# Cross-attention with positional bias, followed by a routed feed-forward block

A Trainium2 kernel in raw Bass, and a series of changes to it. Each change is traced through the code, then its result is given.

The kernel runs three phases, `project`, `attend` and `blend`, each with its own program for SP, Pool, DVE, ACT and PE. Products in `project` use float32r operands split in two: ACT copies the high half, DVE or Pool subtracts it from the source to get the low half, and PE adds the three products named in `PASSES` in one PSUM bank. `project` walks eight batches over four banks of `ps_j`, and for batch 0 `first_keys` takes the key weights, staged in `xn`, chunk by chunk. `attend` covers the 32 head-group and batch pairs in eight rounds of sixteen steps, with later stages lagging by one to three steps, and `blend` does the feed-forward and routing. Semaphore counts order the engines, and those in `Ahead` and `Kept` outlive a phase so that loads and stores can cross its end.

## The inputs

The reference program's inputs, by name, type and shape:

~~~text
x: float32 [8, 512, 512]
ctx_1024: float32 [8, 512, 512]
fside_1x16xSxS2_0: float32 [1, 16, 512, 512]
mask_Bx1xSxS2_ik1: int32 [8, 1, 512, 512]
L0_xattn_Wq: float32 [512, 512]
L0_xattn_bq: float32 [512]
L0_xattn_Wk: float32 [512, 512]
L0_xattn_bk: float32 [512]
L0_xattn_Wv: float32 [512, 512]
L0_xattn_bv: float32 [512]
L0_xattn_Wo: float32 [512, 512]
L0_xattn_bo: float32 [512]
L0_ffn_W1: float32 [2048, 512]
L0_ffn_W2: float32 [512, 2048]
L0_ffn_ln_g: float32 [512]
L0_ffn_ln_b: float32 [512]
L0_ffn_router_W: float32 [256, 512]
L0_ffn_router_b: float32 [256]
L0_ffn_raw_U: float32 [256, 512]
L0_ffn_raw_V: float32 [256, 512]
L0_ffn_gamma: float32 [1, 1, 512]
~~~

## The kernel

This version passes the check below. Parts that the changes do not touch are left out, as marked.

~~~python
from contextlib import ExitStack
import concourse.bass as bass
from concourse import mybir
P = 128
F32 = mybir.dt.float32
F32R = mybir.dt.float32r
I32 = mybir.dt.int32
ALU = mybir.AluOpType
ACT = mybir.ActivationFunctionType
AX_X = mybir.AxisListType.X
PASSES = ((0, 0), (0, 1), (1, 0))
B, S, D, H = 8, 512, 512, 16
DK = D // H
NT = S // P
NC = D // P
HG = P // DK
FF = 2048
NF = FF // P
NB = 256
NL = NB // P
LN_EPS = 1e-5
UNIT_EPS = 1e-6
TAU = 10.0
MASKED = 1.0e9
QSCALE = -1.0 / float(DK) ** 0.5
def build(nc, x, ctxT, bias, mask, WqT, bq, WkT, bk, WvT, bv, WoT, bo, W1T, W2T,
          ln_g, ln_b, rWT, rb, rawU, rawV, gamma, out):
    q_d, k_d = (nc.dram_tensor(n, (NC * B, P, S), F32, kind="Internal").ap() for n in ("q_d", "k_d"))
    v_d = nc.dram_tensor("v_d", (NC * B, S, P), F32, kind="Internal").ap()
    pos_d = nc.dram_tensor("pos_d", (B, S, S), F32, kind="Internal").ap()
    att_d = nc.dram_tensor("att_d", (NC * B, P, S), F32, kind="Internal").ap()
    wo_d = nc.dram_tensor("wo_d", (2, P, NC * D), F32, kind="Internal").ap()
    wf_d = nc.dram_tensor("wf_d", (NF, P, 4, D), F32, kind="Internal").ap()
    with ExitStack() as top:
        ident = top.enter_context(nc.sbuf_tensor("ident", [P, P], F32))
        ones = top.enter_context(nc.sbuf_tensor("ones", [P, P], F32))
        neg_half = top.enter_context(nc.sbuf_tensor("neg_half", [P, NT], F32))
# ... lines 38 to 43 left out
class Ahead:
    def __init__(self, nc, stack):
        def sb(name, shape):
            return stack.enter_context(nc.sbuf_tensor("h_" + name, shape, F32))
# ... lines 48 to 50 left out
        self.qk_in = [stack.enter_context(nc.semaphore(f"h_qk_in{n}")) for n in range(NT)]
        self.bias_in = [stack.enter_context(nc.semaphore(f"h_bias_in{n}")) for n in range(NT)]
        self.pos_in, self.q_out, self.wf_out = (
            stack.enter_context(nc.semaphore("h_" + n)) for n in ("pos_in", "q_out", "wf_out"))
class Kept:
    def __init__(self, nc, stack):
        def sb(name, shape, dt=F32):
            return stack.enter_context(nc.sbuf_tensor("k_" + name, shape, dt))
# ... lines 59 to 62 left out
        self.wo_in, self.lat_in, self.bo_in, self.x_in, self.att_in, self.xb_done = (
            stack.enter_context(nc.semaphore("k_" + n))
            for n in ("wo_in", "lat_in", "bo_in", "x_in", "att_in", "xb_done"))
        self.y_out = [stack.enter_context(nc.semaphore(f"k_y_out{n}")) for n in range(2)]
def tokens(ap):
    return ap.rearrange("(t p) n -> p t n", p=P)
def need(eng, semaphore, count):
    if not isinstance(count, int) or count > 0:
        eng.wait_ge(semaphore, count)
def gate(eng, passed):
    eng.sem_inc(passed, 1)
# ... lines 74 to 83 left out
def project(nc, ident, ones, neg_half, x, ctxT, mask, WqT, bq, WkT, bk, WvT, bv, W1T, W2T,
            q_d, k_d, v_d, pos_d, wf_d, bias, WoT, wo_d, ahead):
    NPJ = 3 * NC
    NPB = 4
    with ExitStack() as ctx:
        def sb(name, shape, dt=F32):
            return ctx.enter_context(nc.sbuf_tensor("p_" + name, shape, dt))
        def sem(name):
            return ctx.enter_context(nc.semaphore("p_" + name))
# ... lines 93 to 117 left out
        ps_t = ctx.enter_context(nc.psum_tensor("p_ps_t", [P, NC, S], F32))
        ps_j = ctx.enter_context(nc.psum_tensor("p_ps_j", [P, NPB, D], F32))
# ... lines 120 to 139 left out
        K_AT, V_AT, Q_AT = 0, NC, NC + NT
        NVQ = NT + NC
        staging = ((2, m_raw[:, :, :].bitcast(F32), vw_in, WvT), (0, pos[:, :, :], qw_in, WqT))
        def walk(eng, body):
            for b in range(B):
                body(b, b < B - 1)
        block = ctx.enter_context(nc.Block())
        @block.sync
        def _(sp):
# ... lines 149 to 177 left out
            def load_ahead(part):
# ... lines 179 to 186 left out
                else:
                    for n in (2 * part - 2, 2 * part - 1):
                        sp.dma_start(ahead.q[:, n, :], q_d[n]).then_inc(ahead.qk_in[n], 16)
                        sp.dma_start(ahead.k[:, n, :], k_d[n]).then_inc(ahead.qk_in[n], 16)
            def body(b, more):
                if b > 0:
                    sp.wait_ge(wf_low, b)
                    load_ff(b)
                if b >= B - 3:
                    load_ahead(b - (B - 3))
                if more:
                    need(sp, cT_low, b)
                    if b == 0:
                        sp.wait_ge(piece_low, 2 * NC)
                    load_c(b + 1)
                    sp.wait_ge(xn_done, NT * (b + 1))
                    load_x(b + 1)
                sp.wait_ge(k_done, NC * (b + 1))
                store_qk(b, k_s, k_d, k_out)
                sp.wait_ge(pos_done, b + 1)
                sp.dma_start(tokens(pos_d[b]), pos[:, :, :]).then_inc(pos_out, 16)
                if more:
                    load_m(b + 1)
                if b == 0:
                    sp.wait_ge(wo_low, 1)
                    store_wo()
                    load_ff(b)
                sp.wait_ge(bank_free, NPB + NVQ * b + NT)
                for c in range(NC):
                    sp.dma_start(tokens(v_d[B * c + b]), v_s[:, :, c * P:(c + 1) * P]).then_inc(v_out, 16)
                if more:
                    sp.wait_ge(bank_free, NPB + NVQ * (b + 1))
                    store_qk(b, q_s, q_d, q_out)
                else:
                    for c in range(NC):
                        if c == NC // 2:
                            sp.wait_ge(wf_low, b + 1)
                            store_ff(b)
                        sp.wait_ge(bank_free, NPB + NVQ * b + NT + c + 1)
                        sp.dma_start(q_d[B * c + b], q_s[:, c, :]).then_inc(q_out, 16)
                if more:
                    sp.wait_ge(wf_low, b + 1)
                    store_ff(b)
            for c in range(NC):
                sp.dma_start(xn[:, c, :], tokens(WkT)[:, c, :]).then_inc(piece_in[c], 16)
                sp.dma_start(c_raw[:, c, :], tokens(ctxT[0])[:, c, :]).then_inc(piece_in[c], 16)
                if c == 1:
                    load_x(0)
            sp.dma_start(bq_c[:, :], bq).then_inc(small_in, 16)
            sp.dma_start(bk_c[:, :], bk).then_inc(small_in, 16)
            sp.dma_start(bv_r[:, :], bv.rearrange("(a n) -> a n", a=1).broadcast_to([P, D])).then_inc(small_in, 16)
            load_weight(0)
            load_weight(1)
# ... lines 240 to 247 left out
        def _(pool):
            pool.memset(ident[:, :], 0.0).then_inc(consts_zeroed, 1)
            pool.memset(ones[:, :], 1.0).then_inc(consts_made, 1)
            pool.memset(neg_half[:, :], -0.5).then_inc(consts_made, 1)
            pool.wait_ge(consts_zeroed, 1)
            pool.affine_select(out=ident[:, :], in_=ident[:, :], compare_op=ALU.not_equal, fill=1.0, base=0,
                               pattern=[[-1, P]], channel_multiplier=1).then_inc(consts_made, 1)
            pool.wait_ge(consts_made, 3)
            def root(b):
                pool.wait_ge(var_done, b + 1)
                pool.tensor_tensor(out=rstd[:, :], in0=var_e[:, :], in1=neg_half[:, :], op=ALU.pow) \
                    .then_inc(rstd_done, 1)
            def body(b, more):
                if b != 1:
                    root(b)
                if b == 0:
                    pool.wait_ge(wo_high, 1)
                    pool.tensor_tensor(out=wf_l[:, :, :, :], in0=wf[:, :, :, :], in1=wf_h[:, :, :, :].bitcast(F32),
                                       op=ALU.subtract).then_inc(wo_low, 1)
                    root(1)
                pool.wait_ge(wf_high, b + 1)
                if b == 0:
                    pool.wait_ge(wo_out, 32)
                pool.tensor_tensor(out=wf_l[:, :, :, :], in0=wf[:, :, :, :], in1=wf_h[:, :, :, :].bitcast(F32),
                                   op=ALU.subtract).then_inc(wf_low, 1)
            walk(pool, body)
        @block.vector
        def _(dve):
            dve.sem_inc(bank_free, NPB)
            def pieces(first, end):
                for c in range(first, end):
                    dve.wait_ge(piece_high, 2 * c + 1)
                    dve.tensor_tensor(out=w_l[1][:, c, :], in0=xn[:, c, :], in1=w_h[1][:, c, :].bitcast(F32),
                                      op=ALU.subtract).then_inc(piece_low, 1)
                    dve.wait_ge(piece_high, 2 * c + 2)
                    dve.tensor_tensor(out=cT_l[:, c, :], in0=c_raw[:, c, :], in1=cT_h[:, c, :].bitcast(F32),
                                      op=ALU.subtract).then_inc(piece_low, 1)
            def weight_low(k):
                n, raw, _, _ = staging[k]
                dve.wait_ge(w_high, k + 1)
                dve.tensor_tensor(out=w_l[n][:, :, :], in0=raw, in1=w_h[n][:, :, :].bitcast(F32),
                                  op=ALU.subtract).then_inc(w_low, 1)
            def context_low(b):
                dve.wait_ge(cT_high, b)
                dve.tensor_tensor(out=cT_l[:, :, :], in0=c_raw[:, :, :], in1=cT_h[:, :, :].bitcast(F32),
                                  op=ALU.subtract).then_inc(cT_low, 1)
            def body(b, more):
                dve.wait_ge(x_in, 16 * b + 16)
# ... lines 296 to 300 left out
                    dve.bn_aggr(mv[:, t, :], stats[:, t, :]).then_inc(mv_done, 1)
                dve.wait_ge(mv_done, NT * (b + 1))
                dve.tensor_scalar(var_e[:, :], mv[:, :, 1], LN_EPS, None, ALU.add).then_inc(var_done, 1)
                if b == 0:
                    pieces(NC // 2, NC)
                dve.wait_ge(rstd_done, b + 1)
                if b == 0:
                    dve.wait_ge(piece_low, 2 * NC)
                for t in range(NT):
                    dve.tensor_scalar(xn[:, t, :], x_raw[:, t, :], mv[:, t, 0:1], rstd[:, t:t + 1],
                                      ALU.subtract, ALU.mult).then_inc(xn_done, 1)
                if b == 0:
                    weight_low(0)
                for c in range(NC):
                    dve.wait_ge(xT_high, NC * b + c + 1)
                    dve.tensor_tensor(out=xT_l[:, c, :], in0=ps_t[:, c, :], in1=xT_h[:, c, :].bitcast(F32),
                                      op=ALU.subtract).then_inc(xT_low, 1)
                if b == 0:
                    weight_low(1)
# ... lines 320 to 332 left out
                for t in range(NT):
                    n = V_AT + t
                    dve.wait_ge(projected, NPJ * b + n + 1)
                    if t == 0:
                        dve.wait_ge(v_out, 16 * NC * (b + 1))
                        if b == 0:
                            dve.wait_ge(small_in, 48)
                    dve.tensor_tensor(out=v_s[:, t, :], in0=ps_j[:, n % NPB, :], in1=bv_r[:, :], op=ALU.add) \
                        .then_inc(bank_free, 1)
                if more:
                    context_low(b + 1)
                dve.wait_ge(fac_row_done, b + 1)
                for c in range(NC):
                    n = Q_AT + c
                    dve.wait_ge(projected, NPJ * b + n + 1)
                    if c == 0:
                        dve.wait_ge(q_out, 16 * (b + 1))
                    dve.scalar_tensor_tensor(out=q_s[:, c, :], in0=ps_j[:, n % NPB, :], scalar=bq_c[:, c:c + 1],
                                             in1=fac_row[:, :], op0=ALU.add, op1=ALU.mult) \
                        .then_inc(bank_free, 1)
            pieces(0, NC // 2)
            dve.wait_ge(consts_made, 3)
            dve.tensor_copy(ones_r[:, :], ones[:, :]).then_inc(diag_done, 1)
            walk(dve, body)
        @block.scalar
        def _(act):
            def weight_high(k):
                n, raw, loaded, _ = staging[k]
                act.wait_ge(loaded, 16)
                act.activation(w_h[n][:, :, :], raw, ACT.Copy).then_inc(w_high, 1)
            def context_high(b):
                act.wait_ge(c_in, 16 * b)
                act.activation(cT_h[:, :, :], c_raw[:, :, :], ACT.Copy).then_inc(cT_high, 1)
            def body(b, more):
                if b == 0:
                    weight_high(0)
                act.wait_ge(k_out, 16 * (b + 1))
                for c in range(NC):
                    n = K_AT + c
                    act.wait_ge(projected, NPJ * b + n + 1)
                    act.activation(k_s[:, c, :], ps_j[:, n % NPB, :], ACT.Identity, bias=bk_c[:, c:c + 1]) \
                        .then_inc(k_done, 1)
                for c in range(NC):
                    act.wait_ge(x_turned, NC * b + c + 1)
                    act.activation(xT_h[:, c, :], ps_t[:, c, :], ACT.Copy).then_inc(xT_high, 1)
                if b == 0:
                    weight_high(1)
                    act.wait_ge(wo_in, 16)
                    act.activation(wf_h[:, :, :, :], wf[:, :, :, :], ACT.Copy).then_inc(wo_high, 1)
                if more:
                    act.wait_ge(projected, NPJ * b + V_AT + NT)
                    context_high(b + 1)
                act.wait_ge(fac_turned, b + 1)
                act.activation(fac_row[:, :], ps_t[:, 0, :], ACT.Copy, scale=QSCALE).then_inc(fac_row_done, 1)
                act.wait_ge(wf_in, 64 * (b + 1))
                act.wait_ge(wf_out, 64 * (b + 1))
                act.wait_ge(wo_out, 32)
                act.activation(wf_h[:, :, :, :], wf[:, :, :, :], ACT.Copy).then_inc(wf_high, 1)
            for c in range(NC):
                act.wait_ge(piece_in[c], 32)
                act.activation(w_h[1][:, c, :], xn[:, c, :], ACT.Copy).then_inc(piece_high, 1)
                act.activation(cT_h[:, c, :], c_raw[:, c, :], ACT.Copy).then_inc(piece_high, 1)
            act.wait_ge(small_in, 48)
            walk(act, body)
        @block.tensor
        def _(pe):
            pe.wait_ge(consts_made, 3)
            for _ in range(8):
                pe.matmul(ps_t[:, 0, 0:P], ones[:, :], ident[:, :], start=True, stop=True)
            def first_keys():
                for k in range(NC):
                    for f, (m, n) in enumerate(PASSES):
                        if m + n == 0:
                            pe.wait_ge(piece_high, 2 * k + 2)
                        else:
                            pe.wait_ge(piece_low, 2 * k + (1 if m else 2))
                        for c in range(NC):
                            if k == 0 and f == 0:
                                pe.wait_ge(bank_free, c + 1)
                            last = pe.matmul(ps_j[:, c, :], (w_h[1], w_l[1])[m][:, k, c * P:(c + 1) * P],
                                             (cT_h, cT_l)[n][:, k, :], start=k == 0 and f == 0,
                                             stop=k == NC - 1 and f == len(PASSES) - 1)
                            if k == NC - 1 and f == len(PASSES) - 1:
                                last.then_inc(projected, 1)
            def body(b, more):
                def product(n, pairs):
                    if n < V_AT:
                        pe.wait_ge(bank_free, NVQ * b + n + 1)
                    elif n < Q_AT:
                        pe.wait_ge(k_done, NC * b + n - V_AT + 1)
                    else:
                        pe.wait_ge(bank_free, NPB + NVQ * b + n - Q_AT + 1)
                    for k, (w, m) in enumerate(pairs):
                        last = pe.matmul(ps_j[:, n % NPB, :], w, m, start=k == 0, stop=k == len(pairs) - 1)
                    last.then_inc(projected, 1)
                def features(w, a, c):
                    cs = slice(c * P, (c + 1) * P)
                    return [(w[m][:, k, cs], a[n][:, k, :]) for k in range(NC) for m, n in PASSES]
                need(pe, cT_low, b)
                if b == 0:
                    first_keys()
                else:
                    for c in range(NC):
                        product(K_AT + c, features((w_h[1], w_l[1]), (cT_h, cT_l), c))
                pe.wait_ge(xn_done, NT * (b + 1))
                for c in range(NC):
                    if c == 0:
                        need(pe, fac_row_done, b)
                    for t in range(NT):
                        last = pe.transpose(ps_t[:, c, t * P:(t + 1) * P], xn[:, t, c * P:(c + 1) * P],
                                            ident[:, :])
                    last.then_inc(x_turned, 1)
                pe.wait_ge(w_low, 1)
                for t in range(NT):
                    ts = slice(t * P, (t + 1) * P)
                    product(V_AT + t, [(a[:, k, ts], w[:, k, :]) for k in range(NC)
                                       for a, w in ((cT_h, w_h[2]), (cT_h, w_l[2]), (cT_l, w_h[2]))])
                pe.wait_ge(diag_done, NT * (b + 1) + 1)
                pe.wait_ge(xT_low, NC * b + 1)
                pe.matmul(ps_t[:, 0, :], ones_r[:, :], fac_diag[:, :, :].rearrange("p t n -> p (t n)"),
                          start=True, stop=True).then_inc(fac_turned, 1)
                pe.wait_ge(w_low, 2)
                pe.wait_ge(xT_low, NC * (b + 1))
                for c in range(NC):
                    product(Q_AT + c, features((w_h[0], w_l[0]), (xT_h, xT_l), c))
            walk(pe, body)
def attend(nc, ident, bias, q_d, k_d, v_d, pos_d, att_d, x, wo_d, bo, rawU, rawV, kept, ahead):
    NG = 4
    GQ = NT
    QR = NG * GQ
    TR = QR * HG
    ROUNDS = NC * B // NG
    NN = 4
    HALF = S // 2
    BANK = (0, 1, 0, 2)
    DVE_NBM = (1, 5, 7, 11)
    with ExitStack() as ctx:
        def sb(name, shape, dt=F32):
            return ctx.enter_context(nc.sbuf_tensor("a_" + name, shape, dt))
        def sem(name):
            return ctx.enter_context(nc.semaphore("a_" + name))
        q, k = ahead.q, ahead.k
        y = sb("y", [P, 2, S])
        v = sb("v", [P, NG, NT, P])
        pos_more = sb("pos", [P, NG - 1, NT, S])
        bias_more = sb("bias_t", [P, HG, NT - 1, S])
# ... lines 479 to 482 left out
        rinv = sb("rinv", [P, 2, 2, HG, 1])
        r_cols = sb("r_cols", [P, 2, 2, HG, DK])
        r_rows = sb("r_rows", [P, 2, HALF])
        ps_s = ctx.enter_context(nc.psum_tensor("a_ps_s", [P, HG, S], F32))
        ps_t = ctx.enter_context(nc.psum_tensor("a_ps_t", [P, 3, S], F32))
        ps_o = ctx.enter_context(nc.psum_tensor("a_ps_o", [P, HALF], F32))
        qk_in = ahead.qk_in
# ... lines 490 to 495 left out
        inverted, cols_spread = sem("inverted"), sem("cols_spread")
        rows_turned, rows_kept = sem("rows_turned"), sem("rows_kept")
        y_done = sem("y_done")
        y_out = kept.y_out
        passed = sem("passed")
        def pos_rows(j, qt, end):
            return ahead.pos[:, qt:end, :] if j == 0 else pos_more[:, j - 1, qt:end, :]
        def bias_rows(i, end, qt):
            return ahead.bias[:, i:end, :] if qt == 0 else bias_more[:, i:end, qt - 1, :]
        def wait_bias(eng, hg, qt):
            eng.wait_ge(*((ahead.bias_in[qt], 16) if hg == 0 else (bias_in[qt], 16 * hg)))
        def lagged(g, j, lag):
            return behind(g, j, lag, QR, ROUNDS)
        def half_end(g, j, lag):
            at = lagged(g, j, lag)
            return at if at and at[1] % 2 == 1 else None
        def group(at):
            return NG * at[0] + at[1] // GQ
        def walk(eng, step, last):
            walk_rounds(eng, step, last, QR, ROUNDS)
        def quad(at):
            return QR * at[0] + at[1]
        def half(at):
            return QR // 2 * at[0] + at[1] // 2
        def nbm_by_dve(j, i):
# ... lines 521 to 529 left out
        def _(sp):
# ... lines 531 to 537 left out
            def store(n, j):
                sp.wait_ge(y_done, 2 * n + 2)
                sp.dma_start(att_d[n], y[:, j % 2, :]).then_inc(y_out[j % 2], 16)
            def before(g, j):
                return (g, j - 1) if j else (g - 1, NG - 1)
# ... lines 543 to 553 left out
            sp.wait_ge(ahead.wf_out, 64 * (B + 1))
            def round_of(g, first):
                for j in range(NG):
                    sp.wait_ge(summed, TR * g + HG * GQ * (j + 1))
# ... lines 558 to 565 left out
            for n in range(2):
                sp.dma_start(kept.wo[n][:, :, :].rearrange("p c n -> p (c n)").bitcast(F32), wo_d[n]).then_inc(kept.wo_in, 16)
            sp.dma_start(kept.x1[:, 0, :, :], tokens(x[0])).then_inc(kept.x_in, 16)
            sp.dma_start(kept.x1[:, 1, 0:NL, :], tokens(rawU)).then_inc(kept.lat_in, 16)
            sp.dma_start(kept.x1[:, 1, NL:2 * NL, :], tokens(rawV)).then_inc(kept.lat_in, 16)
            sp.dma_start(kept.bo_r[:, :], bo.rearrange("(a n) -> a n", a=1).broadcast_to([P, D])).then_inc(kept.bo_in, 16)
            round_of(0, True)
            for g in range(1, ROUNDS - 1):
# ... lines 574 to 577 left out
            first_last = (NC - 1) * B
            sp.wait_ge(y_out[0], 16 * (first_last // 2 + 2))
            sp.dma_start(kept.az[:, :, :], att_d.rearrange("(c b) p n -> b p c n", c=NC)[0]).then_inc(kept.att_in, 16)
            for j in range(NG):
                store(NG * (ROUNDS - 1) + j, j)
        @block.gpsimd
        def _(pool):
            def load_bias(hg, qt):
                rows = slice(qt * P, (qt + 1) * P)
                pool.dma_start(bias_rows(0, HG, qt), bias[0, hg * HG:(hg + 1) * HG, rows, :].rearrange("h p n -> p h n")) \
                    .then_inc(bias_in[qt], 16)
            def step(hg, g, j, half):
                b, qt = j // GQ, j % GQ
                if qt == 0:
                    pool.wait_ge(pos_in[b], 16 * g + 16)
                if half == 0 and b == 0:
                    wait_bias(pool, hg, qt)
                n = HG - nbm_by_dve(j, HG - 1)
                for first, end in ((0, n),) if g + j else ((i, i + 1) for i in range(n)):
                    pool.wait_ge(turned, tiles((g, j)) + end)
                    pool.tensor_tensor(out=t_s[:, j % NN, first:end, :],
                                       in0=pos_rows(b, qt, qt + 1).broadcast_to([P, end - first, S]),
                                       in1=bias_rows(first, end, qt), op=ALU.subtract).then_inc(nbm_pool, end - first)
            halves = B // NG
            for hg in range(NC):
                for half in range(halves):
                    g = hg * halves + half
                    for j in range(QR):
                        step(hg, g, j, half)
                        if hg < NC - 1 and half == halves - 1 and j >= QR - GQ:
                            pool.wait_ge(nbm_pool, count(lambda j, i: not nbm_by_dve(j, i), (g, j), HG - 1))
                            load_bias(hg + 1, j % GQ)
            pool.wait_ge(kept.x_in, 16)
            pool.wait_ge(kept.bo_in, 16)
            for t in range(NT):
                pool.tensor_tensor(out=kept.x1[:, 0, t, :], in0=kept.x1[:, 0, t, :], in1=kept.bo_r[:, :], op=ALU.add) \
                    .then_inc(kept.xb_done, 1)
        @block.tensor
        def _(pe):
            pe.sem_inc(turned, NN * HG)
            def step(g, j, more):
                if more:
# ... lines 620 to 624 left out
                    if at := half_end(g, j, 3):
                        pe.wait_ge(rows_kept, half(at) + 1)
                    for i in range(HG):
                        rows = slice(i * DK, (i + 1) * DK)
# ... lines 629 to 687 left out
        def _(dve):
# ... lines 689 to 713 left out
            def step(g, j, more):
# ... lines 715 to 720 left out
                if at := half_end(g, j, 1):
                    p = at[1] // 2 % 2
                    dve.wait_ge(exped, tiles(at) + HG)
                    need(dve, cols_spread, half(at) - 1)
                    dve.reciprocal(rinv[:, p, :, :, 0], total[:, p, :, :]).then_inc(inverted, 1)
                if at := half_end(g, j, 3):
                    p, h = at[1] // GQ % 2, at[1] % GQ // 2
                    dve.wait_ge(weighed, NT * (half(at) + 1))
                    dve.wait_ge(rows_kept, half(at) + 1)
                    if h == 0:
                        dve.wait_ge(y_out[p], 16 * (NG // 2 * at[0] + at[1] // GQ // 2) + 16)
                    dve.tensor_tensor(out=y[:, p, h * HALF:(h + 1) * HALF], in0=ps_o[:, :], in1=r_rows[:, at[1] // 2 % 2, :],
                                      op=ALU.mult).then_inc(y_done, 1)
            walk(dve, step, 3)
        @block.scalar
        def _(act):
            def keep(at, i):
                act.wait_ge(turned, HG * NN + tiles(at) + i + 1)
                half_free(act, at)
                dst, src = keep_tile(at, i)
                act.activation(dst, src, ACT.Copy).then_inc(kept_act, 1)
            def step(g, j, more):
                at = lagged(g, j, 1)
                if ended := half_end(g, j, 2):
                    p = ended[1] // 2 % 2
                    act.wait_ge(inverted, half(ended) + 1)
                    need(act, rows_turned, half(ended) - 1)
                    act.activation(r_cols[:, p, :, :, :], rinv[:, p, :, :, :].broadcast_to([P, 2, HG, DK]),
                                   ACT.Copy).then_inc(cols_spread, 1)
                if at:
                    keep(at, 0)
                for i in range(HG):
                    if i == 2 and at:
                        keep(at, 2)
                    if more:
                        act.wait_ge(summed, tiles((g, j)) + i + 1)
                        if j % 2 == 0 and i == 0:
                            need(act, inverted, half((g, j)) - 1)
                        act.activation(t_s[:, j % NN, i, :], t_s[:, j % NN, i, :], ACT.Exp, scale=-1.0,
                                       bias=nmax[:, j % NN, i:i + 1], accum_out=total[:, j // 2 % 2, j % 2, i:i + 1]) \
                            .then_inc(exped, 1)
                    if i == 0 and ended:
                        act.wait_ge(rows_turned, half(ended) + 1)
                        need(act, y_done, half(ended) - 1)
                        act.activation(r_rows[:, ended[1] // 2 % 2, :], ps_s[:, 0, 0:HALF], ACT.Copy) \
                            .then_inc(rows_kept, 1)
            walk(act, step, 2)
def blend(nc, ident, ones, neg_half, x, att_d, ln_g, ln_b, rWT, rb, gamma, wf_d, kept, ahead, out):
    LAG = 2
    NG = 4
    NW = 4
    TURNS = NC + NL
    with ExitStack() as ctx:
        def sb(name, shape, dt=F32):
            return ctx.enter_context(nc.sbuf_tensor("n_" + name, shape, dt))
        def sem(name):
            return ctx.enter_context(nc.semaphore("n_" + name))
        hT = [sb("hT_h", [P, NL, S], F32R), sb("hT_l", [P, NL, S], F32R)]
        w1 = sb("w1", [P, NW, 2, NC, P], F32R)
        w2 = sb("w2", [P, NW, 2, D], F32R)
        zT = [sb("zT_h", [P, 2, NC, S], F32R), sb("zT_l", [P, 2, NC, S], F32R)]
        g_f = ahead.pos
        g_h, g_l = sb("g_h", [P, NG, S], F32R), sb("g_l", [P, NG, S], F32R)
        x1, az, wo, bo_r = kept.x1, kept.az, kept.wo, kept.bo_r
        aT = [sb("aT_h", [P, NC, S], F32R), sb("aT_l", [P, NC, S], F32R)]
        ru = [sb("ru_h", [P, NC, 2 * NB], F32R), sb("ru_l", [P, NC, 2 * NB], F32R)]
        vg = [sb("vg_h", [P, NL, D], F32R), sb("vg_l", [P, NL, D], F32R)]
        r_row = sb("r_row", [P, NB])
        g_c, b_c = sb("g_c", [P, NC]), sb("b_c", [P, NC])
# ... lines 790 to 805 left out
        ps_m = ctx.enter_context(nc.psum_tensor("n_ps_m", [P, 2, S], F32))
        ps_h = ctx.enter_context(nc.psum_tensor("n_ps_h", [P, 2, S], F32))
        ps_y = ctx.enter_context(nc.psum_tensor("n_ps_y", [P, NT, D], F32))
# ... lines 809 to 835 left out
        ADD_AT = 5
        O_AT = (6, 7)
        Z_AT = 9
        R_AT = (10, 11, 12)
        FIRST_R = 2
        def h_step(b):
            return 7 if b == 0 else 1
        def att_halves(m):
            return [a[:, 1, :, :] for a in zT] if m == 0 else [a[:, :, :] for a in aT]
        def z_bank(m, c):
            return ps_y[:, c, :] if m == 0 else ps_m[:, c % 2, :]
        def walk(eng, body):
            for b in range(B):
                body(b, b % 2, b < B - 1)
# ... lines 850 to 855 left out
        def _(sp):
            def row(v, n):
                return v.rearrange("(a n) -> a n", a=1).broadcast_to([P, n])
            def load_w1(slot, f):
                sp.dma_start(w1[:, slot, :, :, :].rearrange("p h c n -> p h (c n)").bitcast(F32),
                             wf_d[f][:, 0::2, :]).then_inc(w1_in[slot], 16)
            def load_w2(slot, f):
                sp.dma_start(w2[:, slot, :, :].bitcast(F32), wf_d[f][:, 1::2, :]).then_inc(w2_in[slot], 16)
            def load_att(b):
                sp.dma_start(az[:, :, :], att_d.rearrange("(c b) p n -> b p c n", c=NC)[b]).then_inc(att_in, 16)
            def load_x(b, p):
                sp.dma_start(x1[:, p, :, :], tokens(x[b])).then_inc(x_in, 16)
            def store(b, p):
                sp.wait_ge(y_done, NT * (b + 1))
                sp.dma_start(tokens(out[b]), x1[:, p, :, :]).then_inc(y_out, 16)
            sp.dma_start(rw_f, tokens(rWT)).then_inc(w_in, 16)
            for dst, v, n in ((gam_r, gamma, D), (r_row[:, :], rb, NB)):
                sp.dma_start(dst, row(v, n)).then_inc(rows_in, 16)
            sp.dma_start(g_c[:, :], ln_g).then_inc(rows_in, 16)
            sp.dma_start(b_c[:, :], ln_b).then_inc(rows_in, 16)
            sp.wait_ge(a_low, NC)
            load_att(1)
            sp.wait_ge(xb_done, NT)
            sp.wait_ge(lat_unit, 2 * NL)
            load_x(1, 1)
            for f in range(NW):
                load_w1(f, f)
                load_w2(f, f)
            def body(b, p, more):
                if more and b > 0:
                    if b == 1:
                        for n in range(2):
                            sp.wait_ge(kept.y_out[n], 16 * (NC * B // 2 + 1))
                    sp.wait_ge(turned, TURNS * b + NC)
                    load_att(b + 1)
                for f in range(NF):
                    if more or f < NF - NW:
                        sp.wait_ge(hidden, NF * b + f + 1)
                        load_w1(f % NW, (f + NW) % NF)
                    if block_before(b, f, LAG) and (more or f < NF - LAG):
                        sp.wait_ge(g_used, NF * b + f - LAG + 1)
                        load_w2((f + LAG) % NW, (f + LAG) % NF)
                    if f == 3 and not (isinstance(b, int) and b == 0):
                        store(b - 1, 1 - p)
                    if f == 4 and more and not (isinstance(b, int) and b == 0):
                        sp.wait_ge(y_out, 16 * b)
                        load_x(b + 1, 1 - p)
            walk(sp, body)
            for t in range(NT):
                sp.wait_ge(y_done, NT * (B - 1) + t + 1)
                sp.dma_start(out[B - 1][t * P:(t + 1) * P, :], x1[:, 1, t, :]).then_inc(y_out, 16)
            sp.wait_ge(y_out, 16 * (B - 1 + NT))
        @block.gpsimd
        def _(pool):
            pool.memset(eps_t[:, :], LN_EPS).then_inc(eps_made, 1)
            pool.sem_inc(g_low, NG)
            pool.wait_ge(eps_made, 1)
            def add_bo(m, p, tiles):
                pool.wait_ge(x_in, 16 * m + 16)
                for t in tiles:
                    pool.tensor_tensor(out=x1[:, p, t, :], in0=x1[:, p, t, :], in1=bo_r[:, :], op=ALU.add) \
                        .then_inc(xb_done, 1)
            def roots(m):
                pool.wait_ge(var_done, m + 1)
                pool.tensor_tensor(out=rstd[:, :], in0=var_e[:, :], in1=neg_half[:, :], op=ALU.pow) \
                    .then_inc(rstd_done, 1)
                pool.wait_ge(rstd_done, m + 1)
                pool.tensor_tensor(out=var_z[:, :], in0=rstd[:, :], in1=rstd[:, :], op=ALU.mult).then_inc(vz_done, 1)
                pool.wait_ge(vz_done, 4 * m + 1)
                pool.tensor_tensor(out=var_z[:, :], in0=var_z[:, :], in1=mv[:, :, 1], op=ALU.mult).then_inc(vz_done, 1)
                pool.wait_ge(vz_done, 4 * m + 2)
                pool.tensor_tensor(out=var_z[:, :], in0=var_z[:, :], in1=eps_t[:, :], op=ALU.add).then_inc(vz_done, 1)
                pool.wait_ge(vz_done, 4 * m + 3)
                pool.tensor_tensor(out=rs[:, :], in0=var_z[:, :], in1=neg_half[:, :], op=ALU.pow) \
                    .then_inc(vz_done, 1)
            roots(0)
            add_bo(1, 1, range(NT))
            def body(b, p, more):
                for f in range(NF):
                    n = NF * b + f
                    pool.wait_ge(g_high, n + 1)
                    pool.tensor_tensor(out=g_l[:, f % NG, :], in0=g_f[:, f % NG, :], in1=g_h[:, f % NG, :].bitcast(F32),
                                       op=ALU.subtract).then_inc(g_low, 1)
                    if more and b > 0 and f == ADD_AT:
                        add_bo(b + 1, 1 - p, range(NT))
                    if more and f == O_AT[1]:
                        roots(b + 1)
            walk(pool, body)
# ... lines 944 to 1148 left out
        def _(act):
            def high(n, src, dst):
                act.wait_ge(turned, n)
                act.activation(dst, src, ACT.Copy).then_inc(t_high, 1)
            def z_highs(m, p):
                for c in range(NC):
                    high(TURNS * m + c + 1, z_bank(m, c), zT[0][:, p, c, :])
            def h_highs(m):
                need(act, lat_done, m)
                if m == 0:
                    for n in range(2):
                        act.wait_ge(kept.y_out[n], 16 * (NC * B // 2 + 1))
                for c in range(NL):
                    high(TURNS * m + NC + c + 1, ps_m[:, c % 2, :], hT[0][:, c, :])
            def att_high(m):
# ... lines 1164 to 1166 left out
                for c in range(NC):
                    act.activation(att_halves(m)[0][:, c, :], az[:, c, :], ACT.Copy).then_inc(a_high, 1)
            def keep_lat(m, t):
                act.wait_ge(r_read, NT * m + t + 1)
                act.activation(hl[:, t, :], ps_m[:, t % 2, NB:2 * NB], ACT.Copy).then_inc(hl_read, 1)
            def soften(m):
                act.wait_ge(clip_done, m + 1)
# ... lines 1174 to 1182 left out
            att_high(0)
            act.wait_ge(lat_sq, 2 * NL)
            act.activation(nrm_s[:, :], nrm[:, :], ACT.Sqrt).then_inc(lat_root, 1)
            att_high(1)
            z_highs(0, 0)
            def body(b, p, more):
                for f in range(NF):
                    n = NF * b + f
                    act.wait_ge(hidden, n + 1)
                    act.wait_ge(g_low, n + 1)
                    act.activation(g_f[:, f % NG, :], ps_h[:, f % 2, :], ACT.Gelu).then_inc(gelu_done, 1)
                    if isinstance(b, int) and b == 0:
                        if f == FIRST_R:
                            keep_lat(0, 0)
                            keep_lat(0, 1)
                        if f == FIRST_R + 1:
                            keep_lat(0, 2)
                            keep_lat(0, 3)
                            soften(0)
                        if f == FIRST_R + 2:
                            bound(0)
                    if f == h_step(b):
                        h_highs(b)
                    if not more:
                        continue
                    m, q = b + 1, 1 - p
                    if f == 3 and b > 0:
                        att_high(m)
                    if f == Z_AT:
                        z_highs(m, q)
                    if f == R_AT[0]:
                        keep_lat(m, 0)
                    if f == R_AT[1]:
                        keep_lat(m, 1)
                        keep_lat(m, 2)
                    if f == R_AT[2]:
                        keep_lat(m, 3)
                        soften(m)
                    if f == R_AT[2] + 1:
                        bound(m)
# ... lines 1223 to 1328 left out
            def body(b, p, more):
                m, q = b + 1, 1 - p
                for f in range(NF):
                    up(b, p, f)
                    if more and b > 0 and f in O_AT:
                        project_out(m, 2 * O_AT.index(f))
                    if more and f == Z_AT:
                        turn_z(m, 0)
                        turn_z(m, 1)
                    if more and f == R_AT[1]:
                        route(m, q, 1)
                    if more and f == R_AT[2]:
                        route(m, q, 3)
                    if isinstance(b, int) and b == 0 and f in (FIRST_R, FIRST_R + 1):
                        route(0, p, 2 * (f - FIRST_R))
                    if f == h_step(b) and b > 0:
                        turn_h(b, 0)
                        turn_h(b, 1)
                    if f == h_step(b) + 2:
                        latent(b)
                    if at := block_before(b, f, LAG):
                        down(*at)
                    if isinstance(b, int) and b == 0:
                        if f in (FIRST_R, FIRST_R + 1):
                            route(0, p, 2 * (f - FIRST_R) + 1)
                        if f == h_step(b):
                            turn_h(0, 0)
                            turn_h(0, 1)
                    if more and b > 0 and f in O_AT:
                        project_out(m, 2 * O_AT.index(f) + 1)
                    if more and f == Z_AT:
                        turn_z(m, 2)
                        turn_z(m, 3)
                    if more and f == R_AT[0]:
                        route(m, q, 0)
                    if more and f == R_AT[1]:
                        route(m, q, 2)
# ... lines 1366 to 1368 left out
INPUTS = ("x", "ctxT", "bias", "mask", "WqT", "bq", "WkT", "bk", "WvT", "bv", "WoT", "bo", "W1T", "W2T",
          "ln_g", "ln_b", "rWT", "rb", "rawU", "rawV", "gamma")
def kernel(x, ctx_1024, fside_1x16xSxS2_0, mask_Bx1xSxS2_ik1, L0_xattn_Wq, L0_xattn_bq, L0_xattn_Wk, L0_xattn_bk,
# ... lines 1372 to 1388 left out
    for name in INPUTS:
        a = np.ascontiguousarray(given[name])
        arrays["in_" + name] = a
        aps.append(nc.dram_tensor("in_" + name, a.shape, mybir.dt.from_np(a.dtype), kind="ExternalInput").ap())
    out = nc.dram_tensor("out_x", (B, S, D), F32, kind="ExternalOutput").ap()
# ... lines 1394 to 1397 left out
~~~

## The check

Each version is built for the chip and then run in the instruction-level simulator with its race detector on. The run must end, and the outputs must be finite and agree with the reference within bounds. A version can fail by a data race (a PSUM bank conflict among them), a semaphore race, a deadlock, NaN or inf, wrong values, a read of memory that it has not written, or a refusal by the build. The simulator fills memory that was never written with NaN and refuses most reads of bytes that still belong to an earlier tile.

## Change 1, to the kernel above

~~~diff
--- before.py
+++ after.py
@@ -350,9 +350,16 @@
                     dve.scalar_tensor_tensor(out=q_s[:, c, :], in0=ps_j[:, n % NPB, :], scalar=bq_c[:, c:c + 1],
                                              in1=fac_row[:, :], op0=ALU.add, op1=ALU.mult) \
                         .then_inc(bank_free, 1)
-            pieces(0, NC // 2)
+            for c in range(NC):
+                dve.wait_ge(piece_high, 2 * c + 1)
+                dve.tensor_tensor(out=w_l[1][:, c, :], in0=xn[:, c, :], in1=w_h[1][:, c, :].bitcast(F32),
+                                  op=ALU.subtract).then_inc(piece_low, 1)
+                dve.wait_ge(piece_high, 2 * c + 2)
+                dve.tensor_tensor(out=cT_l[:, c, :], in0=c_raw[:, c, :], in1=cT_h[:, c, :].bitcast(F32),
+                                  op=ALU.subtract).then_inc(piece_low, 1)
             dve.wait_ge(consts_made, 3)
             dve.tensor_copy(ones_r[:, :], ones[:, :]).then_inc(diag_done, 1)
+            dve.wait_ge(small_in, 48)
             walk(dve, body)
         @block.scalar
         def _(act):
~~~

The DVE prologue now runs the low-half subtractions for all NC chunks inline instead of calling `pieces(0, NC // 2)`, and waits for `small_in` before `walk`, while `body` is left as it was. Two things are to be checked: whether `piece_low` at `2 * NC` means that DVE has finished reading `c_raw`, and whether each write of `w_l[1]` and `cT_l` is ordered against the matmuls of `first_keys`.

The prologue loop raises `piece_low` eight times, twice for each of four chunks. `body` still calls `pieces(NC // 2, NC)` at `b == 0`, which takes it on to 12. SP's `sp.wait_ge(piece_low, 2 * NC)` asks for 8 only, a count that is reached before the repeated chunks 2 and 3 read `c_raw`. The count no longer means that DVE has finished with `c_raw`.

In each repeated iteration the write of `w_l[1][:, c, :]` stands ahead of the read of `c_raw`, so it is met first. PE's pass with `m == 1` reads `w_l[1]` chunk 2 once `piece_low` is 5, a count that the prologue already supplies. The second write of chunk 2 waits for `piece_high` at 5, which only ACT raises. PE's first signal, `projected`, comes in its last pass over chunk 3, and DVE awaits it only further down.

PE's read and DVE's write of `w_l[1]` chunk 2 are therefore unordered, a data race. That write repeats the same bytes and alone would not change the stored values.

Verdict: it fails with a data race.

Result: the version failed with a data race.

~~~text
RaceCondition: Single-core race (core 0)
WRITE(p_wk_l) without proper synchronization with prior op READ(p_wk_l) which is PE instruction #41, but this WRITE is only synchronized with PE instructions through #0.
Prior Instruction I-1136 :  PE Matmult wait:S[p_piece_low]>=5 out=[dt.float32@p_ps_j_set:[[2048, 128], [1, 512]]] in=[dt.float32r@p_cT_h_set+1024:[[2048, 128], [1, 512]], dt.float32r@p_wk_l_set+1024:[[2048, 128], [1, 128]]] start_tensor_calc=False stop_tensor_calc=False tile_size=(128, 128) tile_position=(0, 0) 
Current Instruction I-383 : DVE TensorTensor wait:S[p_piece_high]>=5 out=[dt.float32r@p_wk_l_set+1024:[[2048, 128], [1, 512]]] in=[dt.float32@p_xn_set+1024:[[2048, 128], [1, 512]], dt.float32@p_wk_h_set+1024:[[2048, 128], [1, 512]]] op=AluOpType.subtract  update:S[p_piece_low]++1
~~~

## Change 2, to the kernel above

This one passes the check and is taken as given; a later change starts from it.

~~~diff
--- before.py
+++ after.py
@@ -230,8 +230,7 @@
             for c in range(NC):
                 sp.dma_start(xn[:, c, :], tokens(WkT)[:, c, :]).then_inc(piece_in[c], 16)
                 sp.dma_start(c_raw[:, c, :], tokens(ctxT[0])[:, c, :]).then_inc(piece_in[c], 16)
-                if c == 1:
-                    load_x(0)
+            load_x(0)
             sp.dma_start(bq_c[:, :], bq).then_inc(small_in, 16)
             sp.dma_start(bk_c[:, :], bk).then_inc(small_in, 16)
             sp.dma_start(bv_r[:, :], bv.rearrange("(a n) -> a n", a=1).broadcast_to([P, D])).then_inc(small_in, 16)
@@ -274,14 +273,6 @@
         @block.vector
         def _(dve):
             dve.sem_inc(bank_free, NPB)
-            def pieces(first, end):
-                for c in range(first, end):
-                    dve.wait_ge(piece_high, 2 * c + 1)
-                    dve.tensor_tensor(out=w_l[1][:, c, :], in0=xn[:, c, :], in1=w_h[1][:, c, :].bitcast(F32),
-                                      op=ALU.subtract).then_inc(piece_low, 1)
-                    dve.wait_ge(piece_high, 2 * c + 2)
-                    dve.tensor_tensor(out=cT_l[:, c, :], in0=c_raw[:, c, :], in1=cT_h[:, c, :].bitcast(F32),
-                                      op=ALU.subtract).then_inc(piece_low, 1)
             def weight_low(k):
                 n, raw, _, _ = staging[k]
                 dve.wait_ge(w_high, k + 1)
@@ -301,11 +292,7 @@
                     dve.bn_aggr(mv[:, t, :], stats[:, t, :]).then_inc(mv_done, 1)
                 dve.wait_ge(mv_done, NT * (b + 1))
                 dve.tensor_scalar(var_e[:, :], mv[:, :, 1], LN_EPS, None, ALU.add).then_inc(var_done, 1)
-                if b == 0:
-                    pieces(NC // 2, NC)
                 dve.wait_ge(rstd_done, b + 1)
-                if b == 0:
-                    dve.wait_ge(piece_low, 2 * NC)
                 for t in range(NT):
                     dve.tensor_scalar(xn[:, t, :], x_raw[:, t, :], mv[:, t, 0:1], rstd[:, t:t + 1],
                                       ALU.subtract, ALU.mult).then_inc(xn_done, 1)
@@ -335,8 +322,6 @@
                     dve.wait_ge(projected, NPJ * b + n + 1)
                     if t == 0:
                         dve.wait_ge(v_out, 16 * NC * (b + 1))
-                        if b == 0:
-                            dve.wait_ge(small_in, 48)
                     dve.tensor_tensor(out=v_s[:, t, :], in0=ps_j[:, n % NPB, :], in1=bv_r[:, :], op=ALU.add) \
                         .then_inc(bank_free, 1)
                 if more:
@@ -350,9 +335,16 @@
                     dve.scalar_tensor_tensor(out=q_s[:, c, :], in0=ps_j[:, n % NPB, :], scalar=bq_c[:, c:c + 1],
                                              in1=fac_row[:, :], op0=ALU.add, op1=ALU.mult) \
                         .then_inc(bank_free, 1)
-            pieces(0, NC // 2)
+            for c in range(NC):
+                dve.wait_ge(piece_high, 2 * c + 1)
+                dve.tensor_tensor(out=w_l[1][:, c, :], in0=xn[:, c, :], in1=w_h[1][:, c, :].bitcast(F32),
+                                  op=ALU.subtract).then_inc(piece_low, 1)
+                dve.wait_ge(piece_high, 2 * c + 2)
+                dve.tensor_tensor(out=cT_l[:, c, :], in0=c_raw[:, c, :], in1=cT_h[:, c, :].bitcast(F32),
+                                  op=ALU.subtract).then_inc(piece_low, 1)
             dve.wait_ge(consts_made, 3)
             dve.tensor_copy(ones_r[:, :], ones[:, :]).then_inc(diag_done, 1)
+            dve.wait_ge(small_in, 48)
             walk(dve, body)
         @block.scalar
         def _(act):
@@ -397,23 +389,6 @@
         @block.tensor
         def _(pe):
             pe.wait_ge(consts_made, 3)
-            for _ in range(8):
-                pe.matmul(ps_t[:, 0, 0:P], ones[:, :], ident[:, :], start=True, stop=True)
-            def first_keys():
-                for k in range(NC):
-                    for f, (m, n) in enumerate(PASSES):
-                        if m + n == 0:
-                            pe.wait_ge(piece_high, 2 * k + 2)
-                        else:
-                            pe.wait_ge(piece_low, 2 * k + (1 if m else 2))
-                        for c in range(NC):
-                            if k == 0 and f == 0:
-                                pe.wait_ge(bank_free, c + 1)
-                            last = pe.matmul(ps_j[:, c, :], (w_h[1], w_l[1])[m][:, k, c * P:(c + 1) * P],
-                                             (cT_h, cT_l)[n][:, k, :], start=k == 0 and f == 0,
-                                             stop=k == NC - 1 and f == len(PASSES) - 1)
-                            if k == NC - 1 and f == len(PASSES) - 1:
-                                last.then_inc(projected, 1)
             def body(b, more):
                 def product(n, pairs):
                     if n < V_AT:
@@ -423,17 +398,16 @@
                     else:
                         pe.wait_ge(bank_free, NPB + NVQ * b + n - Q_AT + 1)
                     for k, (w, m) in enumerate(pairs):
+                        if b == 0 and n == K_AT and k % len(PASSES) == 0:
+                            pe.wait_ge(piece_low, 2 * (k // len(PASSES)) + 2)
                         last = pe.matmul(ps_j[:, n % NPB, :], w, m, start=k == 0, stop=k == len(pairs) - 1)
                     last.then_inc(projected, 1)
                 def features(w, a, c):
                     cs = slice(c * P, (c + 1) * P)
                     return [(w[m][:, k, cs], a[n][:, k, :]) for k in range(NC) for m, n in PASSES]
                 need(pe, cT_low, b)
-                if b == 0:
-                    first_keys()
-                else:
-                    for c in range(NC):
-                        product(K_AT + c, features((w_h[1], w_l[1]), (cT_h, cT_l), c))
+                for c in range(NC):
+                    product(K_AT + c, features((w_h[1], w_l[1]), (cT_h, cT_l), c))
                 pe.wait_ge(xn_done, NT * (b + 1))
                 for c in range(NC):
                     if c == 0:
@@ -580,6 +554,8 @@
             sp.dma_start(kept.az[:, :, :], att_d.rearrange("(c b) p n -> b p c n", c=NC)[0]).then_inc(kept.att_in, 16)
             for j in range(NG):
                 store(NG * (ROUNDS - 1) + j, j)
+            for n in range(2):
+                sp.wait_ge(y_out[n], 16 * (NC * B // 2 + 1))
         @block.gpsimd
         def _(pool):
             def load_bias(hg, qt):
~~~

## Change 3, on top of change 2

This one passes the check and is taken as given; a later change starts from it.

~~~diff
--- before.py
+++ after.py
@@ -63,7 +63,6 @@
         self.wo_in, self.lat_in, self.bo_in, self.x_in, self.att_in, self.xb_done = (
             stack.enter_context(nc.semaphore("k_" + n))
             for n in ("wo_in", "lat_in", "bo_in", "x_in", "att_in", "xb_done"))
-        self.y_out = [stack.enter_context(nc.semaphore(f"k_y_out{n}")) for n in range(2)]
 def tokens(ap):
     return ap.rearrange("(t p) n -> p t n", p=P)
 def need(eng, semaphore, count):
@@ -252,18 +251,14 @@
             pool.affine_select(out=ident[:, :], in_=ident[:, :], compare_op=ALU.not_equal, fill=1.0, base=0,
                                pattern=[[-1, P]], channel_multiplier=1).then_inc(consts_made, 1)
             pool.wait_ge(consts_made, 3)
-            def root(b):
+            def body(b, more):
                 pool.wait_ge(var_done, b + 1)
                 pool.tensor_tensor(out=rstd[:, :], in0=var_e[:, :], in1=neg_half[:, :], op=ALU.pow) \
                     .then_inc(rstd_done, 1)
-            def body(b, more):
-                if b != 1:
-                    root(b)
                 if b == 0:
                     pool.wait_ge(wo_high, 1)
                     pool.tensor_tensor(out=wf_l[:, :, :, :], in0=wf[:, :, :, :], in1=wf_h[:, :, :, :].bitcast(F32),
                                        op=ALU.subtract).then_inc(wo_low, 1)
-                    root(1)
                 pool.wait_ge(wf_high, b + 1)
                 if b == 0:
                     pool.wait_ge(wo_out, 32)
@@ -446,7 +441,6 @@
         def sem(name):
             return ctx.enter_context(nc.semaphore("a_" + name))
         q, k = ahead.q, ahead.k
-        y = sb("y", [P, 2, S])
         v = sb("v", [P, NG, NT, P])
         pos_more = sb("pos", [P, NG - 1, NT, S])
         bias_more = sb("bias_t", [P, HG, NT - 1, S])
@@ -457,6 +451,7 @@
         rinv = sb("rinv", [P, 2, 2, HG, 1])
         r_cols = sb("r_cols", [P, 2, 2, HG, DK])
         r_rows = sb("r_rows", [P, 2, HALF])
+        y = sb("y", [P, 2, S])
         ps_s = ctx.enter_context(nc.psum_tensor("a_ps_s", [P, HG, S], F32))
         ps_t = ctx.enter_context(nc.psum_tensor("a_ps_t", [P, 3, S], F32))
         ps_o = ctx.enter_context(nc.psum_tensor("a_ps_o", [P, HALF], F32))
@@ -470,7 +465,7 @@
         inverted, cols_spread = sem("inverted"), sem("cols_spread")
         rows_turned, rows_kept = sem("rows_turned"), sem("rows_kept")
         y_done = sem("y_done")
-        y_out = kept.y_out
+        y_out = [sem("y_out0"), sem("y_out1")]
         passed = sem("passed")
         def pos_rows(j, qt, end):
             return ahead.pos[:, qt:end, :] if j == 0 else pos_more[:, j - 1, qt:end, :]
@@ -735,7 +730,7 @@
                         act.activation(t_s[:, j % NN, i, :], t_s[:, j % NN, i, :], ACT.Exp, scale=-1.0,
                                        bias=nmax[:, j % NN, i:i + 1], accum_out=total[:, j // 2 % 2, j % 2, i:i + 1]) \
                             .then_inc(exped, 1)
-                    if i == 0 and ended:
+                    if i == 0 and (ended := half_end(g, j, 2)):
                         act.wait_ge(rows_turned, half(ended) + 1)
                         need(act, y_done, half(ended) - 1)
                         act.activation(r_rows[:, ended[1] // 2 % 2, :], ps_s[:, 0, 0:HALF], ACT.Copy) \
@@ -751,7 +746,6 @@
             return ctx.enter_context(nc.sbuf_tensor("n_" + name, shape, dt))
         def sem(name):
             return ctx.enter_context(nc.semaphore("n_" + name))
-        hT = [sb("hT_h", [P, NL, S], F32R), sb("hT_l", [P, NL, S], F32R)]
         w1 = sb("w1", [P, NW, 2, NC, P], F32R)
         w2 = sb("w2", [P, NW, 2, D], F32R)
         zT = [sb("zT_h", [P, 2, NC, S], F32R), sb("zT_l", [P, 2, NC, S], F32R)]
@@ -759,6 +753,7 @@
         g_h, g_l = sb("g_h", [P, NG, S], F32R), sb("g_l", [P, NG, S], F32R)
         x1, az, wo, bo_r = kept.x1, kept.az, kept.wo, kept.bo_r
         aT = [sb("aT_h", [P, NC, S], F32R), sb("aT_l", [P, NC, S], F32R)]
+        hT = [sb("hT_h", [P, NL, S], F32R), sb("hT_l", [P, NL, S], F32R)]
         ru = [sb("ru_h", [P, NC, 2 * NB], F32R), sb("ru_l", [P, NC, 2 * NB], F32R)]
         vg = [sb("vg_h", [P, NL, D], F32R), sb("vg_l", [P, NL, D], F32R)]
         r_row = sb("r_row", [P, NB])
@@ -815,7 +810,7 @@
         R_AT = (10, 11, 12)
         FIRST_R = 2
         def h_step(b):
-            return 7 if b == 0 else 1
+            return 6 if b == 0 else 1
         def att_halves(m):
             return [a[:, 1, :, :] for a in zT] if m == 0 else [a[:, :, :] for a in aT]
         def z_bank(m, c):
@@ -859,9 +854,6 @@
                 load_w2(f, f)
             def body(b, p, more):
                 if more and b > 0:
-                    if b == 1:
-                        for n in range(2):
-                            sp.wait_ge(kept.y_out[n], 16 * (NC * B // 2 + 1))
                     sp.wait_ge(turned, TURNS * b + NC)
                     load_att(b + 1)
                 for f in range(NF):
@@ -1131,9 +1123,6 @@
                     high(TURNS * m + c + 1, z_bank(m, c), zT[0][:, p, c, :])
             def h_highs(m):
                 need(act, lat_done, m)
-                if m == 0:
-                    for n in range(2):
-                        act.wait_ge(kept.y_out[n], 16 * (NC * B // 2 + 1))
                 for c in range(NL):
                     high(TURNS * m + NC + c + 1, ps_m[:, c % 2, :], hT[0][:, c, :])
             def att_high(m):
~~~

## Change 4, to the kernel above

~~~diff
--- before.py
+++ after.py
@@ -401,7 +401,7 @@
                 pe.matmul(ps_t[:, 0, 0:P], ones[:, :], ident[:, :], start=True, stop=True)
             def first_keys():
                 for k in range(NC):
-                    for f, (m, n) in enumerate(PASSES):
+                    for f, (m, n) in enumerate(((0, 0), (1, 0), (0, 1))):
                         if m + n == 0:
                             pe.wait_ge(piece_high, 2 * k + 2)
                         else:
~~~

In `first_keys` the two correction passes trade places, so the product with `w_l[1]` comes before the product with `cT_l`. Two things are to be checked: whether each pass's wait on `piece_low` covers the low half which that pass reads, and whether `start`, `stop` and the increment of `projected` fall on the first and last matmul of each bank of `ps_j`.

DVE's `pieces` raises `piece_low` to `2 * k + 1` with `w_l[1]` of chunk `k` and to `2 * k + 2` with `cT_l` of that chunk. Pass (1, 0) now comes second and waits for `2 * k + 1`; pass (0, 1) comes third and waits for `2 * k + 2`. The other operands, `cT_h` and `w_h[1]`, were covered by the first pass, which waits for `piece_high` at `2 * k + 2`. Both correction passes find their low halves written, and the waits on `piece_low` now rise in the order in which DVE raises the count. DVE's chunks 2 and 3 await no PE signal, so all eight counts arrive.

The new tuple has three entries, as `PASSES` has. `start` falls on `k == 0`, `f == 0`, which is still (0, 0), once for each of the four banks. `stop` and the increment fall on `k == 3`, `f == 2`, now (0, 1), the last matmul into bank `c`. The Trainium skill's page "TensorE: Matmul & The Clock Gate" has matmuls complete in program order, so `projected` at `c + 1` means that bank `c` holds all twelve products.

Verdict: it passes the check.

Result: the version passed the check.

## Change 5, on top of change 3

~~~diff
--- before.py
+++ after.py
@@ -63,6 +63,7 @@
         self.wo_in, self.lat_in, self.bo_in, self.x_in, self.att_in, self.xb_done = (
             stack.enter_context(nc.semaphore("k_" + n))
             for n in ("wo_in", "lat_in", "bo_in", "x_in", "att_in", "xb_done"))
+        self.y_out = [stack.enter_context(nc.semaphore(f"k_y_out{n}")) for n in range(2)]
 def tokens(ap):
     return ap.rearrange("(t p) n -> p t n", p=P)
 def need(eng, semaphore, count):
@@ -692,8 +693,11 @@
                 if at := half_end(g, j, 1):
                     p = at[1] // 2 % 2
                     dve.wait_ge(exped, tiles(at) + HG)
-                    need(dve, cols_spread, half(at) - 1)
                     dve.reciprocal(rinv[:, p, :, :, 0], total[:, p, :, :]).then_inc(inverted, 1)
+                    dve.wait_ge(inverted, half(at) + 1)
+                    need(dve, rows_turned, half(at) - 1)
+                    dve.tensor_copy(r_cols[:, p, :, :, :], rinv[:, p, :, :, :].broadcast_to([P, 2, HG, DK])) \
+                        .then_inc(cols_spread, 1)
                 if at := half_end(g, j, 3):
                     p, h = at[1] // GQ % 2, at[1] % GQ // 2
                     dve.wait_ge(weighed, NT * (half(at) + 1))
@@ -712,12 +716,6 @@
                 act.activation(dst, src, ACT.Copy).then_inc(kept_act, 1)
             def step(g, j, more):
                 at = lagged(g, j, 1)
-                if ended := half_end(g, j, 2):
-                    p = ended[1] // 2 % 2
-                    act.wait_ge(inverted, half(ended) + 1)
-                    need(act, rows_turned, half(ended) - 1)
-                    act.activation(r_cols[:, p, :, :, :], rinv[:, p, :, :, :].broadcast_to([P, 2, HG, DK]),
-                                   ACT.Copy).then_inc(cols_spread, 1)
                 if at:
                     keep(at, 0)
                 for i in range(HG):
~~~

The spreading of `rinv` into `r_cols` moves from ACT to DVE, directly after the reciprocal, and `Kept` again declares `y_out`. Two things are to be checked: whether PE can reach the `rows_turned` count that DVE awaits without anything DVE issues later, and whether each slot of `rinv` and `r_cols` is rewritten only after its last reader has finished.

At lag 1, DVE handles half `h` and awaits `rows_turned` at `h - 1`, which means the rows of half `h - 2`. Two steps earlier its lag 3 branch handled half `h - 2` and awaited `rows_kept` at `h - 1`. ACT raises `rows_kept` once per half, behind `act.wait_ge(rows_turned, half(ended) + 1)`, which is `h - 1` for that half. The count is already there when DVE arrives, so PE needs nothing that DVE issues later.

Slot `p` is the parity of the half, as a round holds eight halves. `r_cols` of half `h - 2` has been read by PE when `rows_turned` is `h - 1`, exactly the new wait and the one that ACT's removed lines made before the same write. `rinv` is now read only by DVE's copy. Between the copy of half `h - 2` and the reciprocal of half `h` DVE awaits `inverted` at `h`, raised by a reciprocal behind that copy in its FIFO queue.

Within one half, `dve.wait_ge(inverted, half(at) + 1)` separates write from read, one of the remedies that the Trainium skill's page "VectorE: DVE Perf Modes" gives for a read after a write on one engine. `cols_spread` still rises once per half.

Verdict: it passes the check.

Result: the version passed the check.

## Change 6, to the kernel above

~~~diff
--- before.py
+++ after.py
@@ -253,18 +253,14 @@
             pool.affine_select(out=ident[:, :], in_=ident[:, :], compare_op=ALU.not_equal, fill=1.0, base=0,
                                pattern=[[-1, P]], channel_multiplier=1).then_inc(consts_made, 1)
             pool.wait_ge(consts_made, 3)
-            def root(b):
+            def body(b, more):
                 pool.wait_ge(var_done, b + 1)
                 pool.tensor_tensor(out=rstd[:, :], in0=var_e[:, :], in1=neg_half[:, :], op=ALU.pow) \
                     .then_inc(rstd_done, 1)
-            def body(b, more):
-                if b != 1:
-                    root(b)
                 if b == 0:
                     pool.wait_ge(wo_high, 1)
                     pool.tensor_tensor(out=wf_l[:, :, :, :], in0=wf[:, :, :, :], in1=wf_h[:, :, :, :].bitcast(F32),
                                        op=ALU.subtract).then_inc(wo_low, 1)
-                    root(1)
                 pool.wait_ge(wf_high, b + 1)
                 if b == 0:
                     pool.wait_ge(wo_out, 32)
~~~

Pool now computes each `rstd` at the start of its own iteration, so the root for `b == 1` follows the first `wf_low` subtraction instead of preceding the wait for `wf_high`. Two things are to be checked: whether `wf_high` and `wo_out` reach their awaited counts without the second `rstd_done`, and whether `rstd` is rewritten only after DVE has read its previous values.

ACT raises `wf_high` to 1 at the end of its iteration 0, after `fac_turned` at 1, `wf_in` and `wf_out` at 64 and `wo_out` at 32. `fac_turned` needs `diag_done` at 5 and `xT_low` at 1, iteration 0 work of DVE, which waits for `rstd_done` at 1 only. SP calls `store_wo()` and `load_ff(0)` after `wo_low` at 1, which Pool raises ahead of the wait. `wf_out` at 64 is a credit outside the stores: `attend` asks for `64 * (B + 1)` after eight of them. The second `rstd_done` is awaited first in DVE's `body(1)`, so Pool's waits for `wf_high` and `wo_out` end without it.

Pool's second root waits for `var_done` at 2. DVE reaches `var_e` of `b == 1` behind `x_in` at 32, and SP issues `load_x(1)` only after `xn_done` at 4. Those four increments belong to the four `tensor_scalar` operations that read `rstd` in iteration 0. The same chain holds for each later batch, so `rstd` is rewritten only after its reads.

Verdict: it passes the check.

Result: the version passed the check.

## Change 7, on top of change 4

~~~diff
--- before.py
+++ after.py
@@ -335,8 +335,6 @@
                     dve.wait_ge(projected, NPJ * b + n + 1)
                     if t == 0:
                         dve.wait_ge(v_out, 16 * NC * (b + 1))
-                        if b == 0:
-                            dve.wait_ge(small_in, 48)
                     dve.tensor_tensor(out=v_s[:, t, :], in0=ps_j[:, n % NPB, :], in1=bv_r[:, :], op=ALU.add) \
                         .then_inc(bank_free, 1)
                 if more:
@@ -353,6 +351,7 @@
             pieces(0, NC // 2)
             dve.wait_ge(consts_made, 3)
             dve.tensor_copy(ones_r[:, :], ones[:, :]).then_inc(diag_done, 1)
+            dve.wait_ge(small_in, 48)
             walk(dve, body)
         @block.scalar
         def _(act):
@@ -401,19 +400,16 @@
                 pe.matmul(ps_t[:, 0, 0:P], ones[:, :], ident[:, :], start=True, stop=True)
             def first_keys():
                 for k in range(NC):
-                    for f, (m, n) in enumerate(((0, 0), (1, 0), (0, 1))):
-                        if m + n == 0:
-                            pe.wait_ge(piece_high, 2 * k + 2)
-                        else:
-                            pe.wait_ge(piece_low, 2 * k + (1 if m else 2))
-                        for c in range(NC):
-                            if k == 0 and f == 0:
-                                pe.wait_ge(bank_free, c + 1)
+                    pe.wait_ge(piece_low, 2 * k + 2)
+                    for c in range(NC):
+                        if k == 0:
+                            pe.wait_ge(bank_free, c + 1)
+                        for m, n in PASSES:
                             last = pe.matmul(ps_j[:, c, :], (w_h[1], w_l[1])[m][:, k, c * P:(c + 1) * P],
-                                             (cT_h, cT_l)[n][:, k, :], start=k == 0 and f == 0,
-                                             stop=k == NC - 1 and f == len(PASSES) - 1)
-                            if k == NC - 1 and f == len(PASSES) - 1:
-                                last.then_inc(projected, 1)
+                                             (cT_h, cT_l)[n][:, k, :], start=k == 0 and m + n == 0,
+                                             stop=k == NC - 1 and m == 1)
+                        if k == NC - 1:
+                            last.then_inc(projected, 1)
             def body(b, more):
                 def product(n, pairs):
                     if n < V_AT:
~~~

`first_keys` now waits once per chunk on `piece_low` and runs all three passes bank by bank, and DVE's wait for `small_in` moves ahead of `walk`. Two things are to be checked: whether `piece_low` at `2 * k + 2` covers the high and low halves of both operands of chunk `k`, and whether `small_in` reaches 48 without anything DVE issues after that wait.

PE waits for `piece_low` at 2, 4, 6 and 8, one count per chunk. ACT raises `piece_high` to `2 * k + 1` with `w_h[1]` of chunk `k` and to `2 * k + 2` with `cT_h`. DVE awaits each of these before it writes the matching low half, so `piece_low` at `2 * k + 2` covers both halves of both operands. In bank `c` the passes run (0, 0), (0, 1), (1, 0): `start` falls on `k == 0` with `m + n == 0`, and `stop` and the increment fall on `k == 3` with `m == 1`, the last matmul into that bank. `projected` rises four times.

`small_in` reaches 48 from three loads of 16, into `bq_c`, `bk_c` and `bv_r`. SP issues them before its `walk`, behind the piece loads and `load_x(0)`, which feeds `x_in`, the first count that DVE's `body` awaits. Chunks 2 and 3 of the low halves come later on DVE, and these loads do not need them. The wait therefore ends. It also stands ahead of every read of `bv_r` and `bq_c` by DVE, and `dve.wait_ge(piece_low, 2 * NC)` still guards `xn`.

Verdict: it passes the check.

Result: the version passed the check.
